# A change to a kernel

A Trainium2 kernel in raw Bass. Each change is traced through the code before it is run; then its result is given, and at the end why.

## The inputs

From the reference program:

~~~python
kernel_name = 'mk_conv_seq_d1_conv_nchw256_r2_e01132'
_drawn_inputs = setup_inputs
def setup_inputs(seed: int=0):
    np.random.seed(seed)
    _w = jnp.asarray
    def _rec_inputs():
        import jax
        import jax.numpy as jnp
        _gk = jax.random.key(seed)
        x = 7.22e-05 + 1 * jax.random.normal(jax.random.fold_in(_gk, 1), (8, 128, 32, 32), jnp.float32)
        return x
    x = _rec_inputs()
    def _L0_conv_setup():
        import jax, jax.numpy as jnp
        import numpy as np
        B, C, CI, H, W = (8, 128, 64, 32, 32)
        key = jax.random.key(seed)
        ks = jax.random.split(key, 8)
        s = 0.05
        return {'x': jax.random.normal(ks[0], (B, C, H, W), dtype=jnp.float32), 'Wq': jax.random.normal(ks[1], (CI, C), dtype=jnp.float32) * s, 'bq': jax.random.normal(ks[2], (CI,), dtype=jnp.float32) * s, 'Wk': jax.random.normal(ks[3], (CI, C), dtype=jnp.float32) * s, 'bk': jax.random.normal(ks[4], (CI,), dtype=jnp.float32) * s, 'Wv': jax.random.normal(ks[5], (C, C), dtype=jnp.float32) * s, 'bv': jax.random.normal(ks[6], (C,), dtype=jnp.float32) * s, 'gamma': jnp.zeros((1,), dtype=jnp.float32) + 0.5}
    _L0_conv_all = _L0_conv_setup()
    _L0_conv_in = {k: v for k, v in _L0_conv_all.items() if k in ('Wq', 'bq', 'Wk', 'bk', 'Wv', 'bv', 'gamma')}
    del _L0_conv_all
    return {'x': x, 'L0_conv_Wq': _L0_conv_in['Wq'], 'L0_conv_bq': _L0_conv_in['bq'], 'L0_conv_Wk': _L0_conv_in['Wk'], 'L0_conv_bk': _L0_conv_in['bk'], 'L0_conv_Wv': _L0_conv_in['Wv'], 'L0_conv_bv': _L0_conv_in['bv'], 'L0_conv_gamma': _L0_conv_in['gamma']}
def setup_inputs(seed=0):
    import zlib
    import numpy as np
    out = dict(_drawn_inputs(seed))
    spreads = {}
    factors = {'L0_conv_bq': 4.162, 'L0_conv_bk': 8.0}
    for name, (base, spread) in spreads.items():
        noise = np.random.default_rng([zlib.crc32(name.encode()), seed]).standard_normal(out[name].shape)
        drawn = base * np.exp(spread * noise) if base else spread * noise
        out[name] = jnp.asarray(drawn.astype(out[name].dtype))
    for name, factor in factors.items():
        out[name] = (out[name] * factor).astype(out[name].dtype)
    return out
~~~

## The kernel

This version passes the check below. Parts that the changes do not touch are left out, as marked.

~~~python
from collections import namedtuple
from contextlib import ExitStack
import concourse.bass as bass
import concourse.mybir as mybir
BATCHES = 8
CHANNELS = 128
HEAD = 64
PIXELS = 32 * 32
TILE = 128
CHUNK = 512
CHUNKS = PIXELS // CHUNK
TILES = PIXELS // TILE
CHUNK_TILES = CHUNK // TILE
STEPS = CHUNKS * TILES
AHEAD = 2
HALVES = 2
HALF_TILES = CHUNK_TILES // HALVES
RING = 4
# ... lines 19 to 25 stand in the diff
    2: (["mx6a"], ["mx6b"]),
    3: (["mx7a", "mx7b"], []),
    4: ([], ["qk_next"]),
    5: (["mt1"], []),
    6: (["v0_next"], []),
    7: (["out_prev"], []),
    8: ([], []),
    9: (["mx0a_next"], ["mx0b_next"]),
    10: (["mx1a_next"], ["mx1b_next"]),
    11: (["mx2a_next"], ["mx2b_next"]),
    12: (["mx3a_next", "mx3b_next"], []),
    13: ([], ["mt0_next"]),
# ... lines 38 to 47 stand in the diff
def bank_order(bank, jobs):
    return [j for j in jobs if bank in banks_of(j)]
Batch = namedtuple("Batch", "pair parity")
def index(b):
    return 2 * b.pair + b.parity
def after(b):
    return Batch(b.pair, 1) if b.parity == 0 else Batch(b.pair + 1, 0)
def before(b):
    return Batch(b.pair, 0) if b.parity == 1 else Batch(b.pair - 1, 1)
def over_batches(engine, batch_body):
    batch_body(Batch(0, 0), False, True)
    with engine.Fori(0, BATCHES // 2 - 1) as pair:
        batch_body(Batch(pair, 1), True, True)
        batch_body(Batch(pair + 1, 0), True, True)
    batch_body(Batch(BATCHES // 2 - 1, 1), True, False)
def lo_count(b, k):
    mine = [i for i in range(STEPS) if (i in POOL_STEPS) == (k in POOL_STEPS)]
    return len(mine) * index(b) + mine.index(k) + 1
def mx_count(b, job):
    return 2 * TILES * index(b) + 2 * int(job[2]) + "ab".index(job[3]) + 1
def jobs_of(step, has_prev, has_next):
    return [[j for j in jobs if (has_prev or j != "out_prev") and (has_next or not j.endswith("_next"))]
            for jobs in JOBS[step]]
def all_jobs(has_prev, has_next):
    return [j for step in range(STEPS) for jobs in jobs_of(step, has_prev, has_next) for j in jobs]
def wait(engine, semaphore, count):
    if isinstance(count, int) and count <= 0:
# ... lines 75 to 91 stand in the diff
    bf16 = mybir.dt.bfloat16
    ALU = mybir.AluOpType
    ACT = mybir.ActivationFunctionType
    AX = mybir.AxisListType
    x_dram = x.rearrange("b c h w -> b c (h w)")
    out_dram = out.rearrange("b c h w -> b c (h w)")
    with ExitStack() as ctx:
        def sbuf(name, shape, dtype):
            return ctx.enter_context(nc.sbuf_tensor(name, shape, dtype))
        def psum(name, shape, dtype):
            return ctx.enter_context(nc.psum_tensor(name, shape, dtype))
        def sem(name):
            return ctx.enter_context(nc.semaphore(name))
        identity = sbuf("identity", [128, 128], fp32)
        identity_r = sbuf("identity_r", [128, 128], fp32r)
        w_qk = sbuf("w_qk", [2 * HEAD, CHANNELS], fp32)
# ... lines 108 to 114 stand in the diff
        x_sb = sbuf("x_sb", [CHANNELS, 2, PIXELS], fp32)
        x_bias = sbuf("x_bias", [CHANNELS, 2, PIXELS], fp32)
        v_full = sbuf("v_full", [TILE, 2, CHUNK_TILES, CHANNELS], fp32)
        qk_hi = sbuf("qk_hi", [2 * HEAD, PIXELS], fp32r)
        qk_lo = sbuf("qk_lo", [2 * HEAD, PIXELS], fp32r)
        q_hihi = [sbuf(f"q_hihi{p}", [128, PIXELS], fp32r) for p in range(2)]
        k_hilo = [sbuf(f"k_hilo{p}", [128, PIXELS], fp32r) for p in range(2)]
        q_lomax = [sbuf(f"q_lomax{p}", [128, PIXELS], fp32r) for p in range(2)]
        k_hione = [sbuf(f"k_hione{p}", [128, PIXELS], fp32r) for p in range(2)]
        values = [sbuf(f"values{p}", [TILE, TILES, VCOLS], fp32r) for p in range(2)]
        values_b = [sbuf(f"values_b{p}", [TILE, TILES, CHANNELS + 2], bf16) for p in range(2)]
        neg_max = sbuf("neg_max", [TILE, 2, TILES], fp32)
        neg_max_r = sbuf("neg_max_r", [TILE, TILES], fp32r)
        weight = sbuf("weight", [TILE, RING, CHUNK], fp32)
        weight_hi = sbuf("weight_hi", [TILE, RING, CHUNK], fp32r)
        weight_lo = sbuf("weight_lo", [TILE, RING, CHUNK], bf16)
        low_sum = sbuf("low_sum", [TILE, CHUNK_TILES, CHANNELS], fp32)
        total = sbuf("total", [TILE, CHUNK_TILES, CHANNELS], fp32)
        one_over = sbuf("one_over", [TILE, CHUNK_TILES], fp32)
        scaled = sbuf("scaled", [TILE, CHUNK_TILES, CHANNELS], fp32)
        y_sb = sbuf("y_sb", [CHANNELS, CHUNKS, CHUNK], fp32)
# ... lines 136 to 142 stand in the diff
        y_stored = [sem(f"y_stored{h}") for h in range(CHUNKS)]
        pool_setup = sem("pool_setup")
        x_bias_done = sem("x_bias_done")
        v_hi_done = sem("v_hi_done")
        v_lo_done = sem("v_lo_done")
        values_b_done = sem("values_b_done")
# ... lines 149 to 154 stand in the diff
        mt_done = sem("mt_done")
        scores_done = sem("scores_done")
# ... lines 157 to 168 stand in the diff
        weight_lo_done = sem("weight_lo_done")
        sums_freed = sem("sums_freed")
        y_done = sem("y_done")
        block = ctx.enter_context(nc.Block())
        def bank(i):
            return work[:, i * CHUNK:(i + 1) * CHUNK]
        def chunk(h):
# ... lines 176 to 181 stand in the diff
                n = index(b)
                return dram[n] if isinstance(n, int) else dram[bass.ds(sp.snap(n), 1)].rearrange("b c n -> (b c) n")
            def x_of(b):
                return image(x_dram, b)
            def load_x(b, source):
# ... lines 187 to 197 stand in the diff
            def store_y(b, h):
                place = image(out_dram, b)
                sp.wait_ge(y_done, CHUNKS * index(b) + h + 1)
                sp.dma_start(place[:, chunk(h)], y_sb[:, h]).then_inc(y_stored[h], 16)
            def batch(b, has_prev, has_next, load):
                if load:
                    source = x_of(after(after(b)))
                    sp.wait_ge(v_lo_done, CHUNKS * index(b) + CHUNKS)
                    load_x(after(after(b)), source)
                if has_next:
                    spread(after(b))
# ... lines 209 to 221 stand in the diff
                batch(Batch(pair + 1, 0), True, True, True)
            batch(Batch(2, 1), True, True, True)
            batch(Batch(3, 0), True, True, False)
            batch(Batch(3, 1), True, False, False)
            store_y(Batch(3, 1), 1)
            for h in range(CHUNKS):
                sp.wait_ge(y_stored[h], 16 * BATCHES)
        @block.gpsimd
        def _(pool):
            pool.memset(identity[:, :], 0.0).then_inc(pool_setup, 1)
            pool.wait_ge(pool_setup, 1)
            pool.affine_select(out=identity[:, :], in_=identity[:, :], compare_op=ALU.not_equal, fill=1.0,
                               base=0, pattern=[[-1, 128]], channel_multiplier=1).then_inc(pool_setup, 1)
            pool.wait_ge(pool_setup, IDENTITY_MADE)
            pool.tensor_scalar(identity_r[:, :], identity[:, :], 0.0, 1.0, ALU.add, ALU.mult).then_inc(pool_setup, 1)
            made = IDENTITY_MADE + 1
            for p in range(2):
                pool.wait_ge(pool_setup, made)
                pool.memset(values[p][:, :, 2 * CHANNELS:VCOLS].bitcast(fp32), 1.0).then_inc(pool_setup, 1)
                pool.memset(values_b[p][:, :, CHANNELS:CHANNELS + 2], 1.0).then_inc(pool_setup, 1)
                pool.wait_ge(pool_setup, made + 2)
                pool.memset(q_lomax[p][HEAD:128, :].bitcast(fp32), 0.0).then_inc(pool_setup, 1)
                pool.memset(k_hione[p][HEAD:128, :].bitcast(fp32), 0.0).then_inc(pool_setup, 1)
                pool.wait_ge(pool_setup, made + 4)
# ... lines 246 to 256 stand in the diff
            def split_values(b, half):
                tiles = slice(half * CHUNK_TILES, (half + 1) * CHUNK_TILES)
                c = CHUNKS * index(b) + half
                pool.wait_ge(v_full_done, c + 1)
                wait(pool, sums_step, STEPS * (index(b) - 1))
                pool.tensor_scalar(values[b.parity][:, tiles, CHANNELS:2 * CHANNELS], v_full[:, half], 0.0, 1.0,
                                   ALU.add, ALU.mult).then_inc(v_hi_done, 1)
                pool.tensor_scalar(values_b[b.parity][:, tiles, 0:CHANNELS], v_full[:, half], 0.0, 1.0,
                                   ALU.add, ALU.mult).then_inc(values_b_done, 1)
                pool.wait_ge(v_hi_done, c + 1)
                pool.tensor_tensor(values[b.parity][:, tiles, 0:CHANNELS], v_full[:, half],
                                   values[b.parity][:, tiles, CHANNELS:2 * CHANNELS], ALU.subtract).then_inc(v_lo_done, 1)
            def low_weights(b, k):
                g, r = STEPS * index(b) + k, k % RING
                pool.wait_ge(weight_hi_done, g + 1)
                wait(pool, sums_step, g - RING + 1)
                pool.tensor_tensor(weight_lo[:, r], weight[:, r], weight_hi[:, r], ALU.subtract).then_inc(weight_lo_pool_done, 1)
            def scale(b, h):
                pool.wait_ge(sums_freed, HALVES * (CHUNKS * index(b) + h + 1))
                wait(pool, out_turned, CHUNKS * index(b) + h)
                for it in range(CHUNK_TILES):
                    last = pool.tensor_scalar(scaled[:, it], total[:, it], one_over[:, it:it + 1], gamma_col[:, :],
                                              ALU.mult, ALU.mult)
                last.then_inc(scaled_done, 1)
            def batch(b, has_prev, has_next):
                for k in range(STEPS):
                    if k + 1 in POOL_STEPS:
                        low_weights(b, k + 1)
                    if k == 4 and has_prev:
                        scale(before(b), 1)
                    if k == 6 and has_next:
                        split_values(after(b), 0)
                    if k == 7 and has_next:
                        add_bias(after(b))
                    if k == 13:
                        scale(b, 0)
                    if k == 14 and has_next:
                        split_values(after(b), 1)
            add_bias(Batch(0, 0))
            for half in range(CHUNKS):
                split_values(Batch(0, 0), half)
            for n in range(BATCHES):
                batch(Batch(n // 2, n % 2), n > 0, n < BATCHES - 1)
# ... lines 300 to 316 stand in the diff
                    pe.wait_ge(neg_max_done, mx_count(n if job.endswith("_next") else b, job))
                elif job.startswith("mt"):
                    pe.wait_ge(max_rows_done, CHUNKS * index(n if job.endswith("_next") else b) + int(job[2]) + 1)
                elif job == "out_prev":
                    pe.wait_ge(y_done, CHUNKS * index(b))
                elif job == "out_this":
                    pe.wait_ge(y_done, CHUNKS * index(b) + 1)
# ... lines 324 to 348 stand in the diff
                last.then_inc(mt_done, 1)
            def turn_out(n, h, job, takes):
                pe.wait_ge(scaled_done, CHUNKS * index(n) + h + 1)
                take_bank(1, job, *takes)
                for it in range(CHUNK_TILES):
                    last = pe.transpose(bank(1)[:, tile(it)], scaled[:, it], identity[:, :])
                last.then_inc(out_turned, 1)
            def do_job(job, b, n, takes):
# ... lines 357 to 367 stand in the diff
                    turn_out(b, 0, job, takes)
            def score_tile(b, k):
# ... lines 370 to 377 stand in the diff
                          start=False, stop=True).then_inc(scores_done, 1)
            def weighted_sums(b, k):
                h, j, p, r = k // TILES, k % TILES, b.parity, k % RING
                g = STEPS * index(b) + k
                if j % CHUNK_TILES == 0 and h == 0:
                    half = j // CHUNK_TILES
                    pe.wait_ge(v_lo_done, CHUNKS * index(b) + half + 1)
                    pe.wait_ge(values_b_done, CHUNKS * index(b) + half + 1)
                pe.wait_ge(weight_hi_done, g + 1)
                def hi(it, stop=False):
                    return pe.matmul(sums[:, it, 0:VCOLS], weight_hi[:, r, tile(it)], values[p][:, j],
                                     start=(j == 0), stop=stop)
                def lo(it):
                    return pe.matmul(sums[:, it, CHANNELS:VCOLS], weight_lo[:, r, tile(it)], values_b[p][:, j],
                                     start=False, stop=False)
                if j < TILES - 1:
                    for it in range(CHUNK_TILES):
                        if j == 0 and it % HALF_TILES == 0:
                            wait(pe, sums_freed, HALVES * (CHUNKS * index(b) + h - 1) + it // HALF_TILES + 1)
                        hi(it)
                    pe.wait_ge(weight_lo_pool_done if k in POOL_STEPS else weight_lo_done, lo_count(b, k))
                    for it in range(CHUNK_TILES):
                        last = lo(it)
                    last.then_inc(sums_step, 1)
                else:
                    pe.wait_ge(weight_lo_pool_done if k in POOL_STEPS else weight_lo_done, lo_count(b, k))
                    for it in range(CHUNK_TILES):
                        last = lo(it)
                    last.then_inc(sums_step, 1)
                    for it in range(CHUNK_TILES):
# ... lines 408 to 417 stand in the diff
                for k in range(STEPS):
                    if k + AHEAD < STEPS:
                        score_tile(b, k + AHEAD)
                    elif has_next:
                        score_tile(after(b), k + AHEAD - STEPS)
                    ahead, behind = jobs_of(k, has_prev, has_next)
                    for job in ahead:
                        do_job(job, b, after(b), (b, (has_prev, has_next)))
                    weighted_sums(b, k)
                    for job in behind:
                        do_job(job, b, after(b), (b, (has_prev, has_next)))
            over_batches(pe, batch)
            last_batch = Batch(BATCHES // 2 - 1, 1)
            pe.wait_ge(scaled_done, CHUNKS * BATCHES)
            wait_read_out(1, "out_this", last_batch)
            for it in range(CHUNK_TILES):
                last = pe.transpose(bank(1)[:, tile(it)], scaled[:, it], identity[:, :])
# ... lines 435 to 458 stand in the diff
                done = act.activation(q_lomax[n.parity][HEAD:HEAD + 1, chunk(h)], bank(0)[0:1, :], ACT.Copy)
                done.then_inc(max_rows_done, 1)
            def do_job(job, b, n):
# ... lines 462 to 468 stand in the diff
                act.wait_ge(weight_lo_pool_done if k in POOL_STEPS else weight_lo_done, lo_count(b, k))
            def exponentials(b, k):
                g, r = STEPS * index(b) + k, k % RING
                act.wait_ge(scores_done, g + 1)
                if k >= RING:
                    wait_low(b, k - RING)
                elif not isinstance(index(b), int) or index(b) > 0:
                    wait_low(before(b), k - RING + STEPS)
                act.activation(weight[:, r], scores[:, k % 2], ACT.Exp)
                wait(act, sums_step, g - RING + 1)
                act.activation(weight_hi[:, r], scores[:, k % 2], ACT.Exp).then_inc(weight_hi_done, 1)
            def take_low_sum(b, h):
                for half in range(HALVES):
                    c = HALVES * (CHUNKS * index(b) + h) + half
                    its = slice(half * HALF_TILES, (half + 1) * HALF_TILES)
# ... lines 484 to 493 stand in the diff
                for k in range(STEPS):
                    if k == 0 and has_prev:
                        take_low_sum(before(b), 1)
                    if k == TILES:
                        take_low_sum(b, 0)
                    if k + AHEAD < STEPS:
                        exponentials(b, k + AHEAD)
                    elif has_next:
                        exponentials(after(b), k + AHEAD - STEPS)
                    for job in sum(jobs_of(k, has_prev, has_next), []):
                        do_job(job, b, after(b))
            over_batches(act, batch)
# ... lines 506 to 533 stand in the diff
                dve.wait_ge(x_bias_done, index(n) + 1)
                wait(dve, y_stored[h], 16 * index(n))
                done = dve.tensor_tensor(y_sb[:, h], bank(1), x_bias[:, n.parity, chunk(h)], ALU.add)
                done.then_inc(y_done, 1)
            def do_job(job, b, n):
# ... lines 539 to 545 stand in the diff
                    finish(b, 0)
            def low_weights(b, k):
                g, r = STEPS * index(b) + k, k % RING
                dve.wait_ge(weight_hi_done, g + 1)
                wait(dve, sums_step, g - RING + 1)
                dve.tensor_tensor(weight_lo[:, r], weight[:, r], weight_hi[:, r], ALU.subtract).then_inc(weight_lo_done, 1)
            def add_sums(b, h):
                for half in range(HALVES):
                    c = HALVES * (CHUNKS * index(b) + h) + half
                    its = slice(half * HALF_TILES, (half + 1) * HALF_TILES)
                    dve.wait_ge(low_sum_done, c + 1)
                    if half == 0:
                        wait(dve, scaled_done, CHUNKS * index(b) + h)
# ... lines 559 to 566 stand in the diff
                    if k == 0 and has_prev:
                        add_sums(before(b), 1)
                    if k == TILES:
                        add_sums(b, 0)
                    if k + 1 < STEPS:
                        if k + 1 not in POOL_STEPS:
                            low_weights(b, k + 1)
                    elif has_next:
                        low_weights(after(b), 0)
                    for job in sum(jobs_of(k, has_prev, has_next), []):
                        do_job(job, b, after(b))
            over_batches(dve, batch)
            last_batch = Batch(BATCHES // 2 - 1, 1)
            add_sums(last_batch, 1)
            finish(last_batch, 1)
_INS = ["x", "L0_conv_Wq", "L0_conv_bq", "L0_conv_Wk", "L0_conv_bk", "L0_conv_Wv", "L0_conv_bv", "L0_conv_gamma"]
_OUT = (BATCHES, CHANNELS, 32, 32)
def kernel(**inputs):
    import numpy as np
    import concourse.bacc as bacc
    from concourse.bass_utils import run_bass_kernel_spmd
    nc = bacc.Bacc("TRN2", target_bir_lowering=False, num_devices=1)
    arrays, args = {}, []
    for name in _INS:
        a = np.ascontiguousarray(inputs[name])
        arrays[f"in_{name}"] = a
        args.append(nc.dram_tensor(f"in_{name}", a.shape, mybir.dt.from_np(a.dtype), kind="ExternalInput").ap())
    args.append(nc.dram_tensor("out_0", _OUT, mybir.dt.float32, kind="ExternalOutput").ap())
# ... lines 595 to 597 left out
~~~

## The check

Each version is built for the chip and then run in the instruction-level simulator with its race detector on. The run must end, and the outputs must be finite and agree with the reference within bounds. A version can fail by a data race, a semaphore race, a deadlock, NaN or inf, wrong values, a read of memory that it has not written, or a refusal by the build. The simulator fills memory that was never written with NaN and refuses most reads of bytes that still belong to an earlier tile.

## Change 1, to the kernel above

~~~diff
--- before.py
+++ after.py
@@ -19,7 +19,6 @@
 VCOLS = 2 * CHANNELS + 2
 IDENTITY_MADE = 2
 SETUP_MADE = 14
-WEIGHT_LOADS = 7
 JOBS = {
     0: (["mx4a", "mx4b"], []),
     1: (["mx5a"], ["mx5b"]),
@@ -38,10 +37,10 @@
     14: (["v1_next"], []),
     15: (["out_this"], []),
 }
-PROLOGUE_JOBS = ["qk_next", "v0_next", "v1_next", "mx0a_next", "mx0b_next", "mx1a_next", "mx1b_next",
-                 "mx2a_next", "mx2b_next", "mx3a_next", "mx3b_next", "mt0_next"]
+FIRST = ["k0", "q0", "k1", "q1"]
+FIRST_LO = ["k0", "k1", "q0", "q1"]
 POOL_STEPS = (1, 2, 3, 4, 10, 11, 12, 13)
-SPREAD_MX, SPREAD_REST = 4 * 16, 2 * 16
+SPREAD_MX, SPREAD_REST = 4, 2
 BANKS = {"qk": (0, 1), "v0": (0,), "v1": (0,), "mt0": (0,), "mt1": (0,), "out": (1,)}
 def banks_of(job):
     return ("ab".index(job[3]),) if job.startswith("mx") else BANKS[job.split("_")[0]]
@@ -75,17 +74,17 @@
         return
     engine.wait_ge(semaphore, count)
 def job_before(bank, job, b, has_prev, has_next):
-    prologue = bank_order(bank, PROLOGUE_JOBS)
-    if b is None:
-        i = prologue.index(job)
-        return (prologue[i - 1], None) if i else (None, None)
     order = bank_order(bank, all_jobs(has_prev, has_next))
     i = order.index(job)
     if i:
         return order[i - 1], b
     if not has_prev:
-        return prologue[-1], None
+        return None, None
     return bank_order(bank, all_jobs(True, True))[-1], before(b)
+def loads(b, each=1):
+    return 16 * each * (b.pair + b.parity)
+def qk_count(b, h):
+    return CHUNKS * (index(b) - 1) + h + 1
 def attention_program(nc, x, Wq, bq, Wk, bk, Wv, bv, gamma, out):
     fp32 = mybir.dt.float32
     fp32r = mybir.dt.float32r
@@ -108,7 +107,12 @@
         w_v = sbuf("w_v", [CHANNELS, CHANNELS], fp32)
         w_qk_t = sbuf("w_qk_t", [CHANNELS, 2 * HEAD], fp32)
         w_v_t = sbuf("w_v_t", [CHANNELS, CHANNELS], fp32)
+        w_kk_t = sbuf("w_kk_t", [CHANNELS, 2, HEAD], fp32)
+        w_qq_t = sbuf("w_qq_t", [CHANNELS, 2, HEAD], fp32)
         b_qk = sbuf("b_qk", [2 * HEAD, 1], fp32)
+        b_kk = sbuf("b_kk", [2 * HEAD, 1], fp32)
+        b_qq = sbuf("b_qq", [2 * HEAD, 1], fp32)
+        exp_of_identity = sbuf("exp_of_identity", [128, 1], fp32)
         b_v = sbuf("b_v", [CHANNELS, 1], fp32)
         gamma_col = sbuf("gamma_col", [128, 1], fp32)
         gamma_bv = sbuf("gamma_bv", [128, 1], fp32)
@@ -136,7 +140,10 @@
         scores = psum("scores", [TILE, 2, CHUNK], fp32)
         sums = psum("sums", [TILE, CHUNK_TILES, CHUNK], fp32)
         work = psum("work", [128, 2 * CHUNK], fp32)
-        weights_loaded = sem("weights_loaded")
+        w_qk_loaded = sem("w_qk_loaded")
+        biases_loaded = sem("biases_loaded")
+        rest_loaded = sem("rest_loaded")
+        first_x_loaded = [sem(f"first_x_loaded{h}") for h in range(CHUNKS)]
         x_loaded = [sem(f"x_loaded{p}") for p in range(2)]
         spread_mx = [sem(f"spread_mx{p}") for p in range(2)]
         spread_rest = [sem(f"spread_rest{p}") for p in range(2)]
@@ -149,6 +156,7 @@
         weight_lo_pool_done = sem("weight_lo_pool_done")
         scaled_done = sem("scaled_done")
         w_turned = sem("w_turned")
+        first_done = sem("first_done")
         qk_done = sem("qk_done")
         v_done = sem("v_done")
         mx_done = sem("mx_done")
@@ -157,12 +165,16 @@
         sums_step = sem("sums_step")
         sums_done = sem("sums_done")
         out_turned = sem("out_turned")
+        first_hi_done = sem("first_hi_done")
+        first_ones_done = sem("first_ones_done")
         qk_hi_done = sem("qk_hi_done")
         v_full_done = sem("v_full_done")
         weight_hi_done = sem("weight_hi_done")
         low_sum_done = sem("low_sum_done")
         max_rows_done = sem("max_rows_done")
         w_ready = sem("w_ready")
+        b_ready = sem("b_ready")
+        first_lo_done = sem("first_lo_done")
         qk_lo_done = sem("qk_lo_done")
         neg_max_done = sem("neg_max_done")
         neg_max_r_done = sem("neg_max_r_done")
@@ -176,6 +188,12 @@
             return slice(h * CHUNK, (h + 1) * CHUNK)
         def tile(t):
             return slice(t * TILE, (t + 1) * TILE)
+        def wait_x(engine, b):
+            if not isinstance(index(b), int) or index(b) > 0:
+                engine.wait_ge(x_loaded[b.parity], loads(b))
+            else:
+                for h in range(CHUNKS):
+                    engine.wait_ge(first_x_loaded[h], 16)
         @block.sync
         def _(sp):
             def image(dram, b):
@@ -187,11 +205,11 @@
                 sp.dma_start(x_sb[:, b.parity], source).then_inc(x_loaded[b.parity], 16)
             def spread(b):
                 p = b.parity
-                sp.wait_ge(qk_hi_done, CHUNKS * index(b) + CHUNKS)
+                sp.wait_ge(qk_hi_done, qk_count(b, CHUNKS - 1))
                 sp.dma_start(k_hilo[p][0:HEAD, :].bitcast(fp32), qk_hi[HEAD:2 * HEAD, :].bitcast(fp32)).then_inc(spread_mx[p], 16)
                 sp.dma_start(q_hihi[p][0:HEAD, :].bitcast(fp32), qk_hi[0:HEAD, :].bitcast(fp32)).then_inc(spread_mx[p], 16)
                 sp.dma_start(q_hihi[p][HEAD:2 * HEAD, :].bitcast(fp32), qk_hi[0:HEAD, :].bitcast(fp32)).then_inc(spread_mx[p], 16)
-                sp.wait_ge(qk_lo_done, CHUNKS * index(b) + CHUNKS)
+                sp.wait_ge(qk_lo_done, qk_count(b, CHUNKS - 1))
                 sp.dma_start(k_hilo[p][HEAD:2 * HEAD, :].bitcast(fp32), qk_lo[HEAD:2 * HEAD, :].bitcast(fp32)).then_inc(spread_mx[p], 16)
                 sp.dma_start(q_lomax[p][0:HEAD, :].bitcast(fp32), qk_lo[0:HEAD, :].bitcast(fp32)).then_inc(spread_rest[p], 16)
                 sp.dma_start(k_hione[p][0:HEAD, :].bitcast(fp32), qk_hi[HEAD:2 * HEAD, :].bitcast(fp32)).then_inc(spread_rest[p], 16)
@@ -209,13 +227,12 @@
                 if has_prev:
                     store_y(before(b), 1)
                 store_y(b, 0)
-            load_x(Batch(0, 0), x_of(Batch(0, 0)))
-            sp.dma_start(b_qk[0:HEAD, :], bq.rearrange("(p a) -> p a", a=1)).then_inc(weights_loaded, 16)
-            sp.dma_start(b_qk[HEAD:2 * HEAD, :], bk.rearrange("(p a) -> p a", a=1)).then_inc(weights_loaded, 16)
-            sp.dma_start(b_v[:, :], bv.rearrange("(p a) -> p a", a=1)).then_inc(weights_loaded, 16)
-            sp.dma_start(gamma_col[:, :], gamma.rearrange("(p a) -> p a", a=1).broadcast_to([128, 1])).then_inc(weights_loaded, 16)
+            for h in range(CHUNKS):
+                sp.dma_start(x_sb[:, 0, chunk(h)], x_dram[0][:, chunk(h)]).then_inc(first_x_loaded[h], 16)
+            sp.dma_start(w_v[:, :], Wv).then_inc(rest_loaded, 16)
+            sp.dma_start(b_v[:, :], bv.rearrange("(p a) -> p a", a=1)).then_inc(rest_loaded, 16)
+            sp.dma_start(gamma_col[:, :], gamma.rearrange("(p a) -> p a", a=1).broadcast_to([128, 1])).then_inc(rest_loaded, 16)
             load_x(Batch(0, 1), x_of(Batch(0, 1)))
-            spread(Batch(0, 0))
             batch(Batch(0, 0), False, True, True)
             with sp.Fori(0, BATCHES // 2 - 2) as pair:
                 batch(Batch(pair, 1), True, True, True)
@@ -246,11 +263,11 @@
                 pool.memset(k_hione[p][HEAD:HEAD + 1, :].bitcast(fp32), 1.0).then_inc(pool_setup, 1)
                 made += 5
             pool.wait_ge(pool_setup, made)
-            pool.wait_ge(weights_loaded, 16 * WEIGHT_LOADS)
+            pool.wait_ge(rest_loaded, 3 * 16)
             pool.tensor_scalar(gamma_bv[:, :], b_v[:, :], gamma_col[:, :], 1.0, ALU.mult, ALU.mult).then_inc(pool_setup, 1)
             pool.wait_ge(pool_setup, SETUP_MADE)
             def add_bias(b):
-                pool.wait_ge(x_loaded[b.parity], 16 * b.pair + 16)
+                wait_x(pool, b)
                 wait(pool, y_done, CHUNKS * (index(b) - 1))
                 pool.tensor_scalar(x_bias[:, b.parity], x_sb[:, b.parity], gamma_bv[:, :], 1.0,
                                    ALU.add, ALU.mult).then_inc(x_bias_done, 1)
@@ -300,17 +317,12 @@
             scale(Batch(BATCHES // 2 - 1, 1), 1)
         @block.tensor
         def _(pe):
-            pe.wait_ge(pool_setup, IDENTITY_MADE)
-            pe.wait_ge(weights_loaded, 16 * WEIGHT_LOADS)
-            pe.transpose(bank(0)[:, 0:128], w_qk[:, :], identity[:, :]).then_inc(w_turned, 1)
-            pe.transpose(bank(1)[:, 0:128], w_v[:, :], identity[:, :]).then_inc(w_turned, 1)
-            pe.wait_ge(w_ready, 2)
             def wait_read_out(bank_used, job, b):
                 n = Batch(0, 0) if b is None else after(b)
                 if job is None:
-                    pe.wait_ge(w_ready, 2)
+                    pe.wait_ge(*((max_rows_done, 1) if bank_used == 0 else (first_lo_done, len(FIRST_LO))))
                 elif job == "qk_next":
-                    pe.wait_ge(qk_lo_done, CHUNKS * index(n) + bank_used + 1)
+                    pe.wait_ge(qk_lo_done, qk_count(n, bank_used))
                 elif job in ("v0_next", "v1_next"):
                     pe.wait_ge(v_full_done, CHUNKS * index(n) + int(job[1]) + 1)
                 elif job.startswith("mx"):
@@ -324,25 +336,19 @@
             def take_bank(i, job, b, flags):
                 wait_read_out(i, *job_before(i, job, b, *flags))
             def project_qk(n, takes):
-                pe.wait_ge(x_loaded[n.parity], 16 * n.pair + 16)
+                wait_x(pe, n)
                 for h in range(CHUNKS):
                     take_bank(h, "qk_next", *takes)
                     pe.matmul(bank(h), w_qk_t[:, :], x_sb[:, n.parity, chunk(h)], start=True, stop=True).then_inc(qk_done, 1)
-            def project_v(n, half, takes):
-                pe.wait_ge(x_loaded[n.parity], 16 * n.pair + 16)
-                take_bank(0, f"v{half}_next", *takes)
+            def project_v(n, half, place):
                 for t in range(CHUNK_TILES):
-                    last = pe.matmul(bank(0)[:, tile(t)], x_sb[:, n.parity, tile(half * CHUNK_TILES + t)], w_v_t[:, :],
+                    last = pe.matmul(place[:, tile(t)], x_sb[:, n.parity, tile(half * CHUNK_TILES + t)], w_v_t[:, :],
                                      start=True, stop=True)
                 last.then_inc(v_done, 1)
-            def max_scores(n, job, takes):
-                p, t, h = n.parity, int(job[2]), "ab".index(job[3])
-                pe.wait_ge(spread_mx[p], SPREAD_MX * n.pair + SPREAD_MX)
-                take_bank(h, job, *takes)
-                pe.matmul(bank(h), q_hihi[p][:, tile(t)], k_hilo[p][:, chunk(h)], start=True, stop=True).then_inc(mx_done, 1)
-            def turn_max(n, h, job, takes):
-                pe.wait_ge(neg_max_r_done, CHUNKS * index(n) + h + 1)
-                take_bank(0, job, *takes)
+            def max_scores(n, t, h, place):
+                p = n.parity
+                pe.matmul(place, q_hihi[p][:, tile(t)], k_hilo[p][:, chunk(h)], start=True, stop=True).then_inc(mx_done, 1)
+            def turn_max(h):
                 for t in range(CHUNK_TILES):
                     last = pe.transpose(bank(0)[0:1, tile(t)].bitcast(fp32r), neg_max_r[:, h * CHUNK_TILES + t:h * CHUNK_TILES + t + 1],
                                         identity_r[:, :])
@@ -357,11 +363,20 @@
                 if job == "qk_next":
                     project_qk(n, takes)
                 elif job in ("v0_next", "v1_next"):
-                    project_v(n, int(job[1]), takes)
+                    wait_x(pe, n)
+                    take_bank(0, job, *takes)
+                    project_v(n, int(job[1]), bank(0))
                 elif job.startswith("mx"):
-                    max_scores(n if job.endswith("_next") else b, job, takes)
+                    if job.endswith("_next"):
+                        pe.wait_ge(spread_mx[n.parity], loads(n, SPREAD_MX))
+                    half = "ab".index(job[3])
+                    take_bank(half, job, *takes)
+                    max_scores(n if job.endswith("_next") else b, int(job[2]), half, bank(half))
                 elif job.startswith("mt"):
-                    turn_max(n if job.endswith("_next") else b, int(job[2]), job, takes)
+                    m, h = n if job.endswith("_next") else b, int(job[2])
+                    pe.wait_ge(neg_max_r_done, CHUNKS * index(m) + h + 1)
+                    take_bank(0, job, *takes)
+                    turn_max(h)
                 elif job == "out_prev":
                     turn_out(before(b), 1, job, takes)
                 elif job == "out_this":
@@ -370,8 +385,8 @@
                 h, j, p = k // TILES, k % TILES, b.parity
                 if k % TILES == 0:
                     pe.wait_ge(max_rows_done, CHUNKS * index(b) + h + 1)
-                if k == 0:
-                    pe.wait_ge(spread_rest[p], SPREAD_REST * b.pair + SPREAD_REST)
+                if k == 0 and (not isinstance(index(b), int) or index(b) > 0):
+                    pe.wait_ge(spread_rest[p], loads(b, SPREAD_REST))
                 wait(pe, weight_hi_done, STEPS * index(b) + k - 1)
                 pe.matmul(scores[:, k % 2], k_hilo[p][:, tile(j)], q_hihi[p][:, chunk(h)], start=True, stop=False)
                 pe.matmul(scores[:, k % 2], k_hione[p][:, tile(j)], q_lomax[p][:, chunk(h)],
@@ -408,10 +423,39 @@
                         last = hi(it, stop=True)
                         if it % HALF_TILES == HALF_TILES - 1:
                             last.then_inc(sums_done, 1)
-            for job in PROLOGUE_JOBS:
-                if job == "mt0_next":
-                    pe.wait_ge(pool_setup, SETUP_MADE)
-                do_job(job, None, Batch(0, 0), (None, (False, False)))
+            pe.wait_ge(pool_setup, IDENTITY_MADE)
+            pe.wait_ge(w_qk_loaded, 2 * 16)
+            pe.transpose(bank(0)[:, 0:128], w_qk[:, :], identity[:, :]).then_inc(w_turned, 1)
+            def project_first(name):
+                h = int(name[1])
+                place = scores[:, h] if name[0] == "k" else bank(h)
+                pe.wait_ge(first_x_loaded[h], 16)
+                pe.matmul(place, (w_kk_t if name[0] == "k" else w_qq_t)[:, :].rearrange("c a m -> c (a m)"),
+                          x_sb[:, 0, chunk(h)], start=True, stop=True).then_inc(first_done, 1)
+            pe.wait_ge(w_ready, 2)
+            for name in FIRST[:3]:
+                project_first(name)
+            pe.wait_ge(rest_loaded, 3 * 16)
+            pe.transpose(bank(1)[:, 0:128], w_v[:, :], identity[:, :]).then_inc(w_turned, 1)
+            pe.wait_ge(first_hi_done, FIRST.index("q0") + 1)
+            pe.wait_ge(first_lo_done, FIRST_LO.index("k0") + 1)
+            for t in range(CHUNK_TILES):
+                max_scores(Batch(0, 0), t, 0, sums[:, t])
+            pe.wait_ge(first_lo_done, FIRST_LO.index("k1") + 1)
+            for t in range(CHUNK_TILES):
+                pe.wait_ge(neg_max_done, t + 1)
+                max_scores(Batch(0, 0), t, 1, sums[:, t])
+            pe.wait_ge(w_ready, 4)
+            project_first(FIRST[3])
+            pe.wait_ge(first_ones_done, CHUNKS)
+            for half in range(CHUNKS):
+                project_v(Batch(0, 0), half, scores[:, half])
+            pe.wait_ge(neg_max_r_done, 1)
+            pe.wait_ge(pool_setup, SETUP_MADE)
+            pe.wait_ge(first_lo_done, FIRST_LO.index("q0") + 1)
+            turn_max(0)
+            pe.wait_ge(first_hi_done, len(FIRST))
+            pe.wait_ge(v_full_done, CHUNKS)
             for k in range(AHEAD):
                 score_tile(Batch(0, 0), k)
             def batch(b, has_prev, has_next):
@@ -435,24 +479,27 @@
             last.then_inc(out_turned, 1)
         @block.scalar
         def _(act):
-            act.dma_start(w_qk[0:HEAD, :], Wq).then_inc(weights_loaded, 16)
-            act.dma_start(w_qk[HEAD:2 * HEAD, :], Wk).then_inc(weights_loaded, 16)
-            act.dma_start(w_v[:, :], Wv).then_inc(weights_loaded, 16)
-            act.wait_ge(weights_loaded, 16 * WEIGHT_LOADS)
+            act.dma_start(w_qk[HEAD:2 * HEAD, :], Wk).then_inc(w_qk_loaded, 16)
+            act.dma_start(w_qk[0:HEAD, :], Wq).then_inc(w_qk_loaded, 16)
+            for b_twice, bias in ((b_kk, bk), (b_qq, bq)):
+                for half in range(2):
+                    act.dma_start(b_twice[half * HEAD:(half + 1) * HEAD, :],
+                                  bias.rearrange("(p a) -> p a", a=1)).then_inc(biases_loaded, 16)
+            act.wait_ge(pool_setup, IDENTITY_MADE)
+            act.activation(exp_of_identity[:, :], identity[:, 0:1], ACT.Exp)
             def round_qk(n):
                 for h in range(CHUNKS):
-                    act.wait_ge(qk_done, CHUNKS * index(n) + h + 1)
+                    act.wait_ge(qk_done, qk_count(n, h))
                     if h == 0:
                         m = before(n)
-                        if not isinstance(index(n), int) or index(n) > 0:
-                            act.wait_ge(spread_rest[m.parity], SPREAD_REST * m.pair + SPREAD_REST)
-                            act.wait_ge(spread_mx[m.parity], SPREAD_MX * m.pair + SPREAD_MX)
+                        wait(act, spread_rest[m.parity], loads(m, SPREAD_REST))
+                        wait(act, spread_mx[m.parity], loads(m, SPREAD_MX))
                     act.activation(qk_hi[:, chunk(h)], bank(h), ACT.Identity, bias=b_qk[:, :]).then_inc(qk_hi_done, 1)
-            def take_v(n, half):
+            def take_v(n, half, place):
                 c = CHUNKS * index(n) + half
                 act.wait_ge(v_done, c + 1)
                 wait(act, v_lo_done, c - 1)
-                act.activation(v_full[:, half], bank(0).rearrange("p (t c) -> p t c", c=CHANNELS),
+                act.activation(v_full[:, half], place.rearrange("p (t c) -> p t c", c=CHANNELS),
                                ACT.Copy).then_inc(v_full_done, 1)
             def write_max_rows(n, h):
                 act.wait_ge(mt_done, CHUNKS * index(n) + h + 1)
@@ -462,7 +509,7 @@
                 if job == "qk_next":
                     round_qk(n)
                 elif job in ("v0_next", "v1_next"):
-                    take_v(n, int(job[1]))
+                    take_v(n, int(job[1]), bank(0))
                 elif job.startswith("mt"):
                     write_max_rows(n if job.endswith("_next") else b, int(job[2]))
             def wait_low(b, k):
@@ -484,10 +531,22 @@
                     act.wait_ge(sums_done, c + 1)
                     wait(act, sums_freed, c - HALVES + 1)
                     act.activation(low_sum[:, its], sums[:, its, 0:CHANNELS], ACT.Copy).then_inc(low_sum_done, 1)
-            for job in PROLOGUE_JOBS:
-                if job == "mt0_next":
-                    act.wait_ge(pool_setup, SETUP_MADE)
-                do_job(job, None, Batch(0, 0))
+            act.wait_ge(biases_loaded, 4 * 16)
+            for i, name in enumerate(FIRST):
+                h = int(name[1])
+                act.wait_ge(first_done, i + 1)
+                if name[0] == "k":
+                    act.activation(k_hilo[0][:, chunk(h)], scores[:, h], ACT.Identity, bias=b_kk[:, :]).then_inc(first_hi_done, 1)
+                else:
+                    act.activation(q_hihi[0][:, chunk(h)], bank(h), ACT.Identity, bias=b_qq[:, :]).then_inc(first_hi_done, 1)
+                if name == "k1":
+                    for i in range(CHUNKS):
+                        act.activation(k_hione[0][0:HEAD, chunk(i)], scores[0:HEAD, i], ACT.Identity,
+                                       bias=b_kk[0:HEAD, :]).then_inc(first_ones_done, 1)
+            for half in range(CHUNKS):
+                take_v(Batch(0, 0), half, scores[:, half])
+            act.wait_ge(pool_setup, SETUP_MADE)
+            write_max_rows(Batch(0, 0), 0)
             for k in range(AHEAD):
                 exponentials(Batch(0, 0), k)
             def batch(b, has_prev, has_next):
@@ -506,28 +565,21 @@
             take_low_sum(Batch(BATCHES // 2 - 1, 1), 1)
         @block.vector
         def _(dve):
-            for i, w in enumerate((w_qk_t, w_v_t)):
-                dve.wait_ge(w_turned, i + 1)
-                done = dve.tensor_copy(w[:, :], bank(i)[:, 0:128])
-                done.then_inc(w_ready, 1)
-            dve.wait_ge(weights_loaded, 16 * WEIGHT_LOADS)
             def rest_of_qk(n):
                 for h in range(CHUNKS):
-                    dve.wait_ge(qk_hi_done, CHUNKS * index(n) + h + 1)
+                    dve.wait_ge(qk_hi_done, qk_count(n, h))
                     done = dve.scalar_tensor_tensor(qk_lo[:, chunk(h)], bank(h), b_qk[:, :], qk_hi[:, chunk(h)],
                                                     ALU.add, ALU.subtract)
                     done.then_inc(qk_lo_done, 1)
-            def maximum(n, job):
-                t, h = int(job[2]), "ab".index(job[3])
-                dve.wait_ge(mx_done, mx_count(n, job))
-                dve.reduce_max(neg_max[:, h, t:t + 1], bank(h), AX.X, negate=True).then_inc(neg_max_done, 1)
-                if t % CHUNK_TILES == CHUNK_TILES - 1 and h == 1:
-                    c = CHUNKS * index(n) + t // CHUNK_TILES
-                    cols = slice(t + 1 - CHUNK_TILES, t + 1)
-                    dve.wait_ge(neg_max_done, mx_count(n, job))
-                    wait(dve, mt_done, c - 1)
-                    dve.tensor_tensor(neg_max_r[:, cols], neg_max[:, 0, cols], neg_max[:, 1, cols],
-                                      ALU.min).then_inc(neg_max_r_done, 1)
+            def maximum(t, h, place):
+                dve.reduce_max(neg_max[:, h, t:t + 1], place, AX.X, negate=True).then_inc(neg_max_done, 1)
+            def round_max(n, chunk_of):
+                c = CHUNKS * index(n) + chunk_of
+                cols = slice(chunk_of * CHUNK_TILES, (chunk_of + 1) * CHUNK_TILES)
+                dve.wait_ge(neg_max_done, 2 * CHUNK_TILES * (c + 1))
+                wait(dve, mt_done, c - 1)
+                dve.tensor_tensor(neg_max_r[:, cols], neg_max[:, 0, cols], neg_max[:, 1, cols],
+                                  ALU.min).then_inc(neg_max_r_done, 1)
             def finish(n, h):
                 c = CHUNKS * index(n) + h
                 dve.wait_ge(out_turned, c + 1)
@@ -539,7 +591,11 @@
                 if job == "qk_next":
                     rest_of_qk(n)
                 elif job.startswith("mx"):
-                    maximum(n if job.endswith("_next") else b, job)
+                    m, t, h = n if job.endswith("_next") else b, int(job[2]), "ab".index(job[3])
+                    dve.wait_ge(mx_done, mx_count(m, job))
+                    maximum(t, h, bank(h))
+                    if t % CHUNK_TILES == CHUNK_TILES - 1 and h == 1:
+                        round_max(m, t // CHUNK_TILES)
                 elif job == "out_prev":
                     finish(before(b), 1)
                 elif job == "out_this":
@@ -559,8 +615,43 @@
                     dve.reciprocal(one_over[:, its], sums[:, its, 2 * CHANNELS])
                     dve.tensor_tensor(total[:, its], sums[:, its, CHANNELS:2 * CHANNELS], low_sum[:, its],
                                       ALU.add).then_inc(sums_freed, 1)
-            for job in PROLOGUE_JOBS:
-                do_job(job, None, Batch(0, 0))
+            def turned_twice(cols):
+                return bank(0)[:, cols].rearrange("c (a m) -> c a m", a=1).broadcast_to([CHANNELS, 2, HEAD])
+            dve.wait_ge(w_turned, 1)
+            dve.tensor_copy(w_kk_t[:, :], turned_twice(slice(HEAD, 2 * HEAD))).then_inc(w_ready, 1)
+            dve.tensor_copy(w_qq_t[:, :], turned_twice(slice(0, HEAD))).then_inc(w_ready, 1)
+            dve.tensor_copy(w_qk_t[:, :], bank(0)[:, 0:2 * HEAD]).then_inc(w_ready, 1)
+            dve.wait_ge(biases_loaded, 4 * 16)
+            dve.tensor_copy(b_qk[0:HEAD, :], b_qq[0:HEAD, :]).then_inc(b_ready, 1)
+            dve.tensor_copy(b_qk[HEAD:2 * HEAD, :], b_kk[HEAD:2 * HEAD, :]).then_inc(b_ready, 1)
+            def first_lo(name):
+                h = int(name[1])
+                dve.wait_ge(first_hi_done, FIRST.index(name) + 1)
+                if name[0] == "k":
+                    low = slice(HEAD, 2 * HEAD)
+                    done = dve.scalar_tensor_tensor(k_hilo[0][low, chunk(h)], scores[low, h], b_kk[low, :],
+                                                    k_hilo[0][low, chunk(h)], ALU.add, ALU.subtract)
+                else:
+                    done = dve.scalar_tensor_tensor(q_lomax[0][0:HEAD, chunk(h)], bank(h)[0:HEAD, :], b_qq[0:HEAD, :],
+                                                    q_hihi[0][0:HEAD, chunk(h)], ALU.add, ALU.subtract)
+                done.then_inc(first_lo_done, 1)
+            def first_maximum(t, h):
+                dve.wait_ge(mx_done, h * CHUNK_TILES + t + 1)
+                maximum(t, h, sums[:, t])
+            first_lo("k0")
+            first_maximum(0, 0)
+            first_maximum(1, 0)
+            dve.wait_ge(w_turned, 2)
+            dve.tensor_copy(w_v_t[:, :], bank(1)[:, 0:128]).then_inc(w_ready, 1)
+            first_lo("k1")
+            first_maximum(2, 0)
+            first_maximum(3, 0)
+            first_maximum(0, 1)
+            first_lo("q0")
+            for t in range(1, CHUNK_TILES):
+                first_maximum(t, 1)
+            round_max(Batch(0, 0), 0)
+            first_lo("q1")
             low_weights(Batch(0, 0), 0)
             def batch(b, has_prev, has_next):
                 for k in range(STEPS):
~~~

### Trace

1. The diff, in order.
 - Constants: `WEIGHT_LOADS` and `PROLOGUE_JOBS` go; `FIRST`, `FIRST_LO` come; `SPREAD_*` lose their factor 16.
 - `job_before` returns `None, None` for the first use of a bank in batch 0; `loads` and `qk_count` are new.
 - SBUF gains `w_kk_t`, `w_qq_t`, `b_kk`, `b_qq`, `exp_of_identity`. The load semaphores are split, and `first_done`, `first_hi_done`, `first_ones_done`, `b_ready`, `first_lo_done` are new.
 - `wait_x` replaces direct `x_loaded` waits.
 - Sync: batch 0 x arrives by halves; `spread(Batch(0, 0))` is gone; `spread` waits use `qk_count`.
 - Pool: waits on `rest_loaded` and `wait_x`.
 - Tensor: helpers take a place; `score_tile` waits change; a hand-written prologue uses `scores`, `sums` and `bank(0)`/`bank(1)`.
 - Scalar: weight and bias loads, a prologue over `FIRST`, `take_v` from `scores`.
 - Vector: three copies from `bank(0)`, a `b_qk` build, `first_lo`, `first_maximum`, `round_max`.

2. Counts in the steady part. `x_loaded[0]` no longer receives batch 0, so batch 2 needs 16*(1+0)=16; batch 1 on parity 1 needs 16*(0+1)=16; batch 7 needs 16*4=64. These match one load of 16 per batch. `spread_mx` gets four DMAs per spread: batch 1 wants 64, batch 2 wants 64 on parity 0, batch 7 wants 256. `spread_rest` gets 32 per spread, and matches. For n = batch 1, `loads(m)` with m = batch 0 is 0 and `wait` skips it; nothing in batch 0 reads `qk_hi`, so nothing is needed there. `qk_count` for batch 1 gives 1 and 2, and `qk_done` gets its first increments from batch 1. The counts agree.

3. DMA semaphores with several transfers: `w_qk_loaded` is awaited at 32 of 32, `biases_loaded` at 64 of 64, `rest_loaded` at 48 of 48. Each is a full total, so no partial completion can satisfy the wait. `first_x_loaded[h]` carries one DMA each.

4. Prologue on `bank(0)`, by hand. PE: `pe.transpose(bank(0)[:, 0:128], w_qk[:, :], identity[:, :]).then_inc(w_turned, 1)`, value 1. DVE waits `w_turned` 1, then issues three reads of `bank(0)`:
 - `w_kk_t`, bringing `w_ready` to 1;
 - `w_qq_t`, bringing it to 2;
 - `dve.tensor_copy(w_qk_t[:, :], bank(0)[:, 0:2 * HEAD])`, bringing it to 3.
 PE meanwhile has `pe.wait_ge(w_ready, 2)` and then `for name in FIRST[:3]`, which is k0, q0, k1.

5. Where do these go? `place = scores[:, h] if name[0] == "k" else bank(h)`. k0 goes to `scores[:, 0]`, q0 to `bank(0)`, k1 to `scores[:, 1]`. So q0's matmul writes all 512 columns of `bank(0)`, among them the 128 columns that the third copy reads.

6. Does anything order the third copy before q0's matmul? The PE waits before it are `w_ready` 2, then `first_x_loaded[0]` 16, twice, which only the sync DMA raises. `w_ready` 2 is reached by the second copy's completion; the third may still be reading, or not have begun. k0's matmul does not depend on DVE at all. The wait that would cover the third copy, `pe.wait_ge(w_ready, 4)`, stands before q1, after q0. The reverse direction is open too: DVE waits only on `w_turned` 1. The read of the transposed weights and the overwrite by q0 are therefore unordered, and both are in one PSUM bank across all four quadrants. The Trainium skill's PSUM page says that a TensorE write and a VectorE read of one bank and quadrant at the same time raise a collision, and that the hardware does not arbitrate.

7. Other places. `bank(1)`: w_v is transposed into it, read by DVE before `w_ready` 4, and q1 is written after `w_ready` 4. That is ordered. `bank(0)` again for `turn_max(0)`: PE waits `first_lo_done` 3, the place of q0 in `FIRST_LO`, and the DVE calls run k0, k1, q0, q1. ACT's reading of q0 comes before DVE's by `first_hi_done` 2. Ordered.

8. `scores` reuse: `project_v` follows `first_ones_done` 2 and `first_lo_done` 2, which cover ACT's and DVE's reads of k0 and k1. Do the ACT reads for `k_hione` and the DVE read for k1 collide? ACT uses partitions 0-63 and DVE 64-127, which are different quadrants. `score_tile` follows `v_full_done` 2.

9. `sums` reuse: the b half overwrites tile t after `neg_max_done` t+1, and the a-half maxima run in order t = 0 to 3. The first weighted sums come after `neg_max_r_done` 1, which follows all eight maxima.

10. Deadlock? DVE needs `mx_done` 1 after k0's low part; PE gets there with `rest_loaded`, `first_hi_done` 2 and `first_lo_done` 1, all reachable. For `mx_done` 5 PE needs `first_lo_done` 2, which DVE gives before it asks. q1 needs `w_ready` 4, given earlier. The chain closes without a cycle.

11. `b_qk`: nobody waits on `b_ready`. ACT reads `b_qk` in batch 1's `round_qk`, after `qk_done`, and PE has by then waited on later DVE increments (`first_lo_done`, `neg_max_r_done`). The Trainium skill states a strict FIFO queue for VectorE, so this is ordered through later completions, though indirectly.

12. Operands: the `first_lo` inputs, scalar and output share a start partition (64 or 0), with one tensor input from PSUM. The matmul operands `w_kk_t` and `x_sb` are both fp32. The broadcast PSUM read repeats 64 columns with step 0, only as a source. No refusal is visible. The first-batch `k_hilo`, `k_hione`, `q_hihi` and `q_lomax` halves all have writers before their first reads.

13. Weighing. The build should go through and no cycle of waits appears. The fault is the `bank(0)` overlap: `w_ready` is awaited at 2 while the third copy, the one for `w_qk_t`, still reads the bank that q0 overwrites. The missing order exists on every schedule, so the race detector should report it early in the prologue. If it went unreported, damaged `w_qk_t` would spoil batches 1 to 7, but that depends on timing and comes later. The forecast is a data race on PSUM.

Verdict before the run: it fails with a data race (chance of passing: 5 in 100).

### Result

The version failed with a data race.

~~~text
PsumBankConflict: PSUM bank conflict (core 0): PE WRITE(work) and the earlier DVE READ(work) both use PSUM bank 6, partitions 0-31, and nothing orders them: the earlier instruction is DVE instruction #3 and engine PE is only synchronized with DVE instructions through #2.
Prior Instruction I-2696 : DVE TensorCopy out=[dt.float32@w_qk_t_set:[[128, 128], [1, 128]]] in=[dt.float32@work_set:[[1024, 128], [1, 128]]]  update:S[w_ready]++1
Current Instruction I-638 :  PE Matmult wait:S[first_x_loaded0]>=16 out=[dt.float32@work_set:[[1024, 128], [1, 512]]] in=[dt.float32@x_sb_set:[[2048, 128], [1, 512]], dt.float32@w_qq_t_set:[[128, 128], [1, 128]]] start_tensor_calc=True stop_tensor_calc=True tile_size=(128, 128) tile_position=(0, 0)  update:S[first_done]++1
~~~

## Trying a fix

Step 6 found it. DVE #3 is the `w_qk_t` copy, I-2696, reading `work`, bank 6. PE's I-638 is q0's matmul, synchronized only through #2, as `pe.wait_ge(w_ready, 2)` gives. A repair can make PE await the third increment before q0.

~~~diff
--- before.py
+++ after.py
@@ -433,5 +433,5 @@
                 pe.matmul(place, (w_kk_t if name[0] == "k" else w_qq_t)[:, :].rearrange("c a m -> c (a m)"),
                           x_sb[:, 0, chunk(h)], start=True, stop=True).then_inc(first_done, 1)
-            pe.wait_ge(w_ready, 2)
+            pe.wait_ge(w_ready, 3)
             for name in FIRST[:3]:
                 project_first(name)
~~~

Count 3 arrives when the third copy completes, so q0 can no longer overwrite what DVE reads. That copy needs only `w_turned` 1, already given by PE, so no cycle appears; the fourth increment needs `w_turned` 2, which PE raises after this wait. The remaining risk is a fault hidden behind the first, such as the unawaited `b_ready`, though its reads look ordered through `first_lo_done`. Passing is likely. Chance of passing: 86 in 100.

The patched version passed the check.

The pass confirms that a wait for 3 orders q0 behind the third copy and closes no cycle; the patched version was not run on a chip. The patch cures the fault, and the rest of the change stands. It gives up the overlap of k0 with the `w_qk_t` copy: k0 writes `scores[:, 0]` and needs only count 1. A wait for 3 placed just before q0 would keep that overlap.

## Why change 1 failed

The rule is the checker's: two engines' accesses to one PSUM bank and quadrant need an order. The Trainium skill's PSUM page gives the same rule for the chip. The kernel before the change waited for `w_ready` 2 when only two copies existed, so 2 covered them all.

The missing order is real on a chip: an overlap would raise `PSUM_COLLISION` and could spoil the copy, and a q0 ahead of it would give `w_qk_t` wrong weights for batches 1 to 7. k0 runs first, so the copy may finish in time; the failing version was not run there.

The trace in hindsight. Steps 4 to 6 decided it, and the message and the passing run bear them out.

Step 6 also holds a false clause, "k0's matmul does not depend on DVE at all". k0 reads `w_kk_t`, which the first vector copy writes, and it stands behind the same `w_ready` wait. What is true is that k0 does not need the third copy. The finding is unaffected.

The patched version still leaves `b_ready` unawaited, so its pass settles for the checker the indirect order of `b_qk` in step 11.

To carry over. When a change adds another reader of a PSUM bank, check the next write by another engine to the quadrants it reads: the waits before that write, direct or through later completions, must cover the last reader's completion, not just the increment for the operand the writer needs. Where the reader raises an existing semaphore, recount the waits on it.
